# A change to a kernel

A Trainium2 kernel in Tile for eight cores. Each change is traced through the code before it is run; then its result is given, and at the end why.

## The inputs

From the reference program:

~~~python
kernel_name = 'mk_sandwich_d1_jaxref_r2_cc0a2e'
_drawn_inputs = setup_float32
def setup_float32(seed: int=0):
    np.random.seed(seed)
    _w = jnp.asarray
    def _L0_attn_setup():
        import jax, jax.numpy as jnp
        import numpy as np
        B, S, D = (8, 1024, 512)
        key = jax.random.key(0)
        x = jax.random.normal(key, (B, S, D), dtype=jnp.float32)
        return {'x': x}
    _L0_attn_in = _L0_attn_setup()
    def _L0_ffn_setup():
        import jax, jax.numpy as jnp
        import numpy as np
        NUM_EXPERTS = 8
        TOP_K = 2
        D_MODEL = 512
        EXPERT_CAP = 256
        B, S = (4, 1024)
        key = jax.random.key(0)
        ks = jax.random.split(key, 4)
        scale = 1.0 / np.sqrt(D_MODEL)
        x = jax.random.normal(ks[0], (B, S, D_MODEL), dtype=jnp.float32)
        gate_w = jax.random.normal(ks[1], (D_MODEL, NUM_EXPERTS), dtype=jnp.float32) * scale
        w1 = jax.random.normal(ks[2], (NUM_EXPERTS, D_MODEL, EXPERT_CAP), dtype=jnp.float32) * scale
        b1 = jnp.zeros((NUM_EXPERTS, EXPERT_CAP), dtype=jnp.float32)
        w2 = jax.random.normal(ks[3], (NUM_EXPERTS, EXPERT_CAP, D_MODEL), dtype=jnp.float32) * (1.0 / np.sqrt(EXPERT_CAP))
        b2 = jnp.zeros((NUM_EXPERTS, D_MODEL), dtype=jnp.float32)
        return {'x': x, 'gate_w': gate_w, 'w1': w1, 'b1': b1, 'w2': w2, 'b2': b2}
    _L0_ffn_in = _L0_ffn_setup()
    _d = {'L0_attn_x': _L0_attn_in['x'], 'L0_ffn_gate_w': _L0_ffn_in['gate_w'], 'L0_ffn_w1': _L0_ffn_in['w1'], 'L0_ffn_b1': _L0_ffn_in['b1'], 'L0_ffn_w2': _L0_ffn_in['w2'], 'L0_ffn_b2': _L0_ffn_in['b2']}
    _x0 = _d['L0_attn_x']
    _d['L0_attn_x'] = jax.random.normal(jax.random.fold_in(jax.random.key(0), 1), (8, 1024, 512), dtype=_x0.dtype)
    del _x0
    return _d
def setup_float32(seed=0):
    import zlib
    import numpy as np
    out = dict(_drawn_inputs(seed))
    spreads = {'L0_ffn_b1': (0.0, 0.1), 'L0_ffn_b2': (0.0, 0.1)}
    factors = {}
    for name, (base, spread) in spreads.items():
        noise = np.random.default_rng([zlib.crc32(name.encode()), seed]).standard_normal(out[name].shape)
        drawn = base * np.exp(spread * noise) if base else spread * noise
        out[name] = jnp.asarray(drawn.astype(out[name].dtype))
    for name, factor in factors.items():
        out[name] = (out[name] * factor).astype(out[name].dtype)
    return out
def setup_inputs():
    return {k: jnp.asarray(v).astype(jnp.bfloat16) for k, v in setup_float32(0).items()}
~~~

## The kernel

This version passes the check below.

~~~python
import contextlib
import concourse.bass as bass
from concourse import mybir
from concourse.libnrt import (
    PhysicalAddress,
    get_dma_mask_from_physical,
    logical_to_physical_core_id,
)
from concourse.masks import make_identity
ACT = mybir.ActivationFunctionType
ALU = mybir.AluOpType
AX = mybir.AxisListType
ET = mybir.EngineType
BF = mybir.dt.bfloat16
F32 = mybir.dt.float32
I32 = mybir.dt.int32
U32 = mybir.dt.uint32
EPS = 1e-5
NE = 8
D = 512
NT = 8
def input_shard_spec():
    return {"L0_attn_x": (("core_a", "core_b", "hbm"), None, None)}
def kernel(tc, ins, outs):
    nc = tc.nc
    x, gw = ins["L0_attn_x"], ins["L0_ffn_gate_w"]
    w1, b1, w2, b2 = ins["L0_ffn_w1"], ins["L0_ffn_b1"], ins["L0_ffn_w2"], ins["L0_ffn_b2"]
    out = outs[0]
    V, A, G, T, S = nc.vector, nc.scalar, nc.gpsimd, nc.tensor, nc.sync
    groups = [[0, 1], [2, 3, 4], [5, 6, 7]]
    onchip = (0, 2)
    group_of = {i: n for n, g in enumerate(groups) for i in g}
    CAP = [128 * len(g) for g in groups]
    with (
        tc.tile_pool(name="const", bufs=1) as cp,
        tc.tile_pool(name="big", bufs=1) as bp,
        tc.tile_pool(name="work", bufs=3) as wp,
        tc.tile_pool(name="small", bufs=4) as sp,
        tc.tile_pool(name="dram", bufs=1, space=bass.MemoryType.DRAM) as dp,
        tc.psum_pool(name="ps1", bufs=1) as ps1,
        contextlib.ExitStack() as pools,
    ):
        recv = bp.tile([128, 7, NT, D], BF, name="recv")
        xs = bp.tile([128, NT, D], BF, name="xs")
        gws = cp.tile([128, 4, NE], BF, name="gws")
        b1s = cp.tile([128, NE, 2], BF, name="b1s")
        w1s = bp.tile([128, NE * 1024], BF, name="w1s")
        w2s = bp.tile([128, NE * 1024], BF, name="w2s")
        b2B = bp.tile([128, NE * D], BF, name="b2B")
        xg = [dp.tile([NE * c, D], BF, name=f"xg{g}") for g, c in enumerate(CAP)]
        yg = [dp.tile([NE * c, D], BF, name=f"yg{g}") for g, c in enumerate(CAP)]
        zt = cp.tile([128, D], BF, name="zt")
        G.memset(zt[:], 0.0)
        for t in range(NT):
            S.dma_start(out=xs[:, t, :], in_=x[0, t * 128:(t + 1) * 128, :])
        with nc.allow_non_contiguous_dma("small weights"):
            S.dma_start(out=gws[:], in_=gw.rearrange("(k p) e -> p k e", p=128))
            S.dma_start(out=b1s[:], in_=b1.rearrange("e (c p) -> p e c", p=128))
        x1 = bp.tile([128, NT, D], F32, name="x1")
        xT = x1[:, 0:4].rearrange("p a b -> p (a b)").bitcast(BF).rearrange("p (k t) -> p k t", k=4)
        for h in range(2):
            S.dma_start_transpose(out=xT[:, :, h * 512:(h + 1) * 512], in_=x[0, h * 512:(h + 1) * 512, :])
        def zero(g):
            S.dma_start(out=xg[g][0:1024, :].rearrange("(p r) d -> p r d", p=128),
                        in_=zt[:].unsqueeze(1).to_broadcast([128, 8, D]))
        for g in range(3):
            zero(g)
        for e in range(NE):
            S.dma_start(out=w1s[:, e * 1024:(e + 1) * 1024].rearrange("p (k h) -> p k h", k=4),
                        in_=w1[e].rearrange("(k p) h -> p k h", p=128))
        for e in range(NE):
            S.dma_start(out=w2s[:, e * 1024:(e + 1) * 1024].rearrange("p (c d) -> p c d", c=2),
                        in_=w2[e].rearrange("(c p) d -> p c d", p=128))
        S.dma_start(out=b2B[:], in_=b2[:, :].flatten().partition_broadcast(128))
        ident = cp.tile([128, 128], BF, name="ident")
        make_identity(nc, ident[:])
        neg_half = cp.tile([128, 8], F32, name="neg_half")
        G.memset(neg_half[:], -0.5)
        ones_b = cp.tile([128, 128], BF, name="ones_b")
        G.memset(ones_b[:], 1.0)
        xnT = bp.tile([128, 4, 1024], BF, name="xnT")
        P = bp.tile([128, NT, 1024], BF, name="P")
        vhi = bp.tile([128, NT, D], BF, name="vhi")
        xth = xnT[:].rearrange("p k (a b) -> p (k a) b", a=2)
        ob = vhi
        mv0 = cp.tile([128, NT, 2], F32, name="mv0")
        r0 = cp.tile([128, NT], F32, name="r0")
        nb0 = cp.tile([128, NT], F32, name="nb0")
        xG = cp.tile([128, NT, NE], F32, name="xG")
        vG = cp.tile([128, NT, 2, NE], BF, name="vG")
        banks = [ps1.tile([128, 512], F32, name=f"bank{i}") for i in range(2)]
        turns = {"t": 0, "m": 0, "s": 0, "c": 0}
        def tp_turn(bank=None):
            turns["t"] += 1
            b = bank if bank is not None else turns["t"] % 2
            o = turns["t"] // 2 % 2 * 256 if bank is None else 0
            v = banks[b][:, o:o + 256]
            return v.bitcast(BF).rearrange("p (k c) -> p k c", k=4)
        def h_turn():
            turns["m"] += 1
            o = turns["m"] // 2 % 2 * 256
            return banks[turns["m"] % 2][:, o:o + 256].rearrange("p (a b) -> p a b", b=128)
        def m_turn(n, w, bank=None):
            if bank is not None:
                turns["c"] += 1
                o = 256 + turns["c"] % 8 * 32
                return banks[bank][:, o:o + n * w].rearrange("p (a b) -> p a b", b=w)
            turns["s"] += 1
            o = turns["s"] // 2 % 8 * 64
            return banks[turns["s"] % 2][:, o:o + n * w].rearrange("p (a b) -> p a b", b=w)
        def stats(mv, src):
            st = sp.tile([128, 6], F32, name="st")
            V.bn_stats(st[:], src)
            V.bn_aggr(mv, st[:])
        def norm_pair(t0):
            p2 = slice(t0, t0 + 2)
            V.scalar_tensor_tensor(nb0[:, p2], mv0[:, p2, 0], -1.0, r0[:, p2], ALU.mult, ALU.mult)
            for t in (t0, t0 + 1):
                xn = wp.tile([128, D], BF, name="xn")
                if t % 2 == 0:
                    V.tensor_scalar(xn[:], xs[:, t, :], mv0[:, t, 0:1], r0[:, t:t + 1], ALU.subtract, ALU.mult)
                else:
                    A.activation(xn[:], xs[:, t, :], ACT.Identity, bias=nb0[:, t:t + 1], scale=r0[:, t:t + 1])
                tp = tp_turn()
                for k in range(4):
                    T.transpose(tp[:, k, :], xn[:, k * 128:(k + 1) * 128], ident[:])
                A.copy(xnT[:, :, t * 128:(t + 1) * 128], tp)
        with tc.manual_schedule(engines={ET.DVE}):
            for t0 in range(0, NT, 2):
                for t in (t0, t0 + 1):
                    stats(mv0[:, t, :], xs[:, t, :])
                ve = sp.tile([128, 2], F32, name="ve")
                G.tensor_scalar(ve[:], mv0[:, t0:t0 + 2, 1], EPS, None, ALU.add)
                G.tensor_tensor(r0[:, t0:t0 + 2], ve[:], neg_half[:, 0:2], ALU.pow)
                if t0 >= 2:
                    norm_pair(t0 - 2)
            norm_pair(NT - 2)
        upper = cp.tile([128, 128], BF, name="upper")
        G.affine_select(upper[:], ones_b[:], pattern=[[1, 128]], compare_op=ALU.is_gt, fill=0.0,
                        base=0, channel_multiplier=-1)
        iota8 = cp.tile([128, NE], F32, name="iota8")
        G.iota(iota8[:], pattern=[[1, NE]], base=0, channel_multiplier=0,
               allow_small_or_imprecise_dtypes=True)
        row = cp.tile([128, 1], F32, name="row")
        G.iota(row[:], pattern=[[1, 1]], base=-128, channel_multiplier=1, allow_small_or_imprecise_dtypes=True)
        b1f = cp.tile([128, NE * 2], F32, name="b1f")
        G.tensor_copy(b1f[:], b1s[:].rearrange("p e c -> p (e c)"))
        gmp = m_turn(1, NE)[:, 0]
        for k in range(4):
            T.matmul(gmp, lhsT=ones_b[:], rhs=gws[:, k, :], start=(k == 0), stop=(k == 3))
        gm = cp.tile([128, NE], F32, name="gm")
        V.tensor_scalar(gm[:], gmp, 1.0 / D, None, ALU.mult)
        gc = cp.tile([128, 4, NE], F32, name="gc")
        V.tensor_tensor(gc[:], gws[:], gm[:].unsqueeze(1).to_broadcast([128, 4, NE]), ALU.subtract)
        gcb = cp.tile([128, 4, 2, NE], BF, name="gcb")
        V.tensor_copy(gcb[:, :, 0, :], gc[:])
        V.tensor_tensor(gcb[:, :, 1, :], gc[:], gcb[:, :, 0, :], ALU.subtract)
        scores_pool = contextlib.ExitStack()
        ps2 = scores_pool.enter_context(tc.psum_pool(name="ps2", bufs=3))
        for j in range(NT):
            s = ps2.tile([128, 2, 512], F32, name="s")
            mh = sp.tile([128, 2], F32, name="mh")
            for h in range(2):
                for k in range(4):
                    T.matmul(s[:, h, :], lhsT=xnT[:, k, j * 128:(j + 1) * 128],
                             rhs=xnT[:, k, h * 512:(h + 1) * 512], start=(k == 0), stop=(k == 3))
                V.reduce_max(mh[:, h:h + 1], s[:, h, :], axis=AX.X, negate=True)
            nm = sp.tile([128, 1], F32, name="nm")
            V.tensor_tensor(nm[:], mh[:, 0:1], mh[:, 1:2], ALU.min)
            sm = sp.tile([128, 1], F32, name="sm")
            A.activation(P[:, j, :], s[:].rearrange("p a b -> p (a b)"), ACT.Exp, bias=nm[:], accum_out=sm[:])
            a = sp.tile([128, 1], F32, name="a")
            V.reciprocal(a[:], sm[:])
            V.tensor_mul(a[:], a[:], r0[:, j:j + 1])
            eng = G if j < 5 else V
            eng.tensor_scalar(vhi[:, j, :], xs[:, j, :], mv0[:, j, 0:1], a[:], ALU.subtract, ALU.mult)
            xgp = m_turn(1, NE)[:, 0]
            for k in range(4):
                for hl in range(2):
                    T.matmul(xgp, lhsT=xT[:, k, j * 128:(j + 1) * 128], rhs=gcb[:, k, hl, :],
                             start=(k == 0 and hl == 0), stop=(k == 3 and hl == 1))
            V.tensor_copy(xG[:, j, :], xgp)
            vg = sp.tile([128, NE], F32, name="vg")
            V.tensor_scalar(vg[:], xG[:, j, :], a[:], None, ALU.mult)
            V.tensor_copy(vG[:, j, 0, :], vg[:])
            V.tensor_tensor(vG[:, j, 1, :], vg[:], vG[:, j, 0, :], ALU.subtract)
        scores_pool.close()
        ps3 = pools.enter_context(tc.psum_pool(name="ps3", bufs=5))
        banks.append(pools.enter_context(tc.psum_pool(name="ps4", bufs=1)).tile([128, 512], F32, name="bank2"))
        nmx = cp.tile([128, NT], F32, name="nmx")
        V.tensor_scalar(nmx[:], mv0[:, :, 0], -1.0, None, ALU.mult)
        tws = cp.tile([128, NT], F32, name="tws")
        tw2 = cp.tile([128, NT], F32, name="tw2")
        xslot = cp.tile([128, NT, 2], U32, name="xslot")
        pos = cp.tile([128, NT, 2], F32, name="pos")
        idf = cp.tile([128, NT, 2], F32, name="idf")
        selb = cp.tile([128, NT, NE], BF, name="selb")
        val = cp.tile([128, NT, NE], BF, name="val")
        oh = cp.tile([128, NT, 2, NE], BF, name="oh")
        mxs = cp.tile([128, NT, 8], F32, name="mxs")
        r2s = cp.tile([128, NT], F32, name="r2s")
        ctx = {}
        def context_mm(i0, j_outer=False):
            c = [ps3.tile([128, D], F32, name="c") for _ in range(2)]
            m = m_turn(2, NE)
            def gate(q):
                sl = slice((i0 + q) * 128, (i0 + q + 1) * 128)
                for j in range(NT):
                    for hl in range(2):
                        T.matmul(m[:, q, :], lhsT=P[:, j, sl], rhs=vG[:, j, hl, :],
                                 start=(j == 0 and hl == 0), stop=(j == NT - 1 and hl == 1))
            def main(q, j):
                sl = slice((i0 + q) * 128, (i0 + q + 1) * 128)
                T.matmul(c[q][:], lhsT=P[:, j, sl], rhs=vhi[:, j, :], start=(j == 0), stop=(j == NT - 1))
            if j_outer:
                for j in range(NT):
                    main(0, j)
                    main(1, j)
                gate(0)
                gate(1)
            else:
                for q in range(2):
                    for j in range(NT):
                        main(q, j)
                    gate(q)
            ctx[i0] = [c, m, sp.tile([128, 2], F32, name="vc"), sp.tile([128, 2], F32, name="rc"),
                       sp.tile([128, 2], F32, name="ss"), sp.tile([128, 2], F32, name="nbc")]
        def context_v(i0, q):
            c, m, vc, r, ss, nb = ctx[i0]
            sq = wp.tile([128, D], BF, name="sq", bufs=2)
            A.activation(sq[:], c[q][:], ACT.Square, accum_out=vc[:, q:q + 1])
        def context_r(i0):
            c, m, vc, r, ss, nb = ctx[i0]
            G.tensor_scalar(vc[:], vc[:], 1.0 / D, EPS, ALU.mult, ALU.add)
            G.tensor_tensor(r[:], vc[:], neg_half[:, 0:2], ALU.pow)
            if i0 == 6:
                mS = sp.tile([128, 2, NE], F32, name="mS", bufs=1)
                A.copy(mS[:], m)
                ctx[i0][1] = mS
        def context_x(i0):
            c, m, vc, r, ss, nb = ctx[i0]
            for q in range(2):
                i = i0 + q
                V.scalar_tensor_tensor(x1[:, i, :], c[q][:], r[:, q:q + 1], xs[:, i, :], ALU.mult, ALU.add)
                sq = wp.tile([128, D], BF, name="sq", bufs=2)
                A.activation(sq[:], x1[:, i, :], ACT.Square, bias=nmx[:, i:i + 1], accum_out=ss[:, q:q + 1])
        def context_r2(i0):
            c, m, vc, r, ss, nb = ctx[i0]
            p2 = slice(i0, i0 + 2)
            G.tensor_scalar(ss[:], ss[:], 1.0 / D, EPS, ALU.mult, ALU.add)
            r2 = r2s[:, p2]
            G.tensor_tensor(r2, ss[:], neg_half[:, 0:2], ALU.pow)
            G.tensor_tensor(nb[:], nmx[:, p2], r2, ALU.mult)
        def context_n(i0):
            nb = ctx[i0][5]
            for q in range(2):
                A.activation(xth[:, i0 + q, :], x1[:, i0 + q, :], ACT.Identity, bias=nb[:, q:q + 1],
                             scale=r2s[:, i0 + q:i0 + q + 1])
        def context_g(i0):
            c, m, vc, r, ss, nb = ctx[i0]
            p2 = slice(i0, i0 + 2)
            lg = sp.tile([128, 2, NE], F32, name="lg")
            ix = sp.tile([128, 2, 8], U32, name="ix")
            for q in range(2):
                V.scalar_tensor_tensor(lg[:, q, :], m[:, q, :], r[:, q:q + 1], xG[:, i0 + q, :], ALU.mult, ALU.add)
            for q in range(2):
                V.max(mxs[:, i0 + q, :], lg[:, q, :])
            for q in range(2):
                V.max_index(ix[:, q, :], mxs[:, i0 + q, :], lg[:, q, :])
            V.tensor_copy(idf[:, p2], ix[:, :, 0:2])
            o = oh[:, p2]
            V.tensor_tensor(o.rearrange("p a b e -> p (a b) e"), iota8[:].unsqueeze(1).to_broadcast([128, 4, NE]),
                            idf[:, p2].rearrange("p a b -> p (a b)").unsqueeze(2).to_broadcast([128, 4, NE]),
                            ALU.is_equal)
            V.tensor_tensor(selb[:, p2, :], o[:, :, 0, :], o[:, :, 1, :], ALU.add)
        pres = {}
        def count_before(tiles):
            pre = m_turn(len(tiles), NE, 2)
            for q, i in enumerate(tiles):
                g = groups[group_of[i]]
                T.matmul(pre[:, q, :], lhsT=upper[:], rhs=selb[:, i, :], start=True, stop=(i == g[0]))
                for u in g[:g.index(i)]:
                    T.matmul(pre[:, q, :], lhsT=ones_b[:], rhs=selb[:, u, :], start=False, stop=(u == i - 1))
            pres[tiles[0]] = pre
        def slots(tiles):
            n, i0, pre = len(tiles), tiles[0], pres.pop(tiles[0])
            pt = slice(i0, i0 + n)
            V.scalar_tensor_tensor(val[:, pt], selb[:, pt], -128.0, pre, ALU.mult, ALU.add)
            pr = sp.tile([128, 2, 2, NE], F32, name="pr")
            for k in range(2):
                V.tensor_tensor(pr[:, 0:n, k, :], oh[:, pt, k, :], pre, ALU.mult)
            V.reduce_sum(pos[:, pt].rearrange("p a b -> p (a b)"),
                         pr[:, 0:n].rearrange("p a b e -> p (a b) e"), axis=AX.X)
            pi = sp.tile([128, 2, 2], I32, name="pi")
            V.tensor_copy(pi[:, 0:n], pos[:, pt])
            xf = sp.tile([128, 2, 2], F32, name="xf")
            V.scalar_tensor_tensor(xf[:, 0:n], idf[:, pt], 128.0, pos[:, pt], ALU.mult, ALU.add)
            V.tensor_scalar(pi[:, 0:n], pi[:, 0:n], 7, None, ALU.arith_shift_right)
            V.scalar_tensor_tensor(xslot[:, pt], pi[:, 0:n], 896.0, xf[:, 0:n], ALU.mult, ALU.add)
        scat = [[] for _ in groups]
        def scatter(i):
            gi = group_of[i]
            for k in range(2):
                ins_ = G.indirect_dma_start(
                    out=xg[gi][:, :], out_offset=bass.IndirectOffsetOnAxis(ap=xslot[:, i, k:k + 1], axis=0),
                    in_=xth[:, i, :], in_offset=None)
                for prev in scat[gi]:
                    tc.declare_no_dep(ins_.ins, prev.ins, reason="scatters write disjoint rows")
                scat[gi].append(ins_)
        dmx = cp.tile([128, NT, 8], F32, name="dmx")
        es = cp.tile([128, NT, 8], F32, name="es")
        def gate_probs(t0, t1):
            n = t1 - t0
            d = dmx[:, t0:t1]
            V.tensor_tensor(d, mxs[:, t0:t1], mxs[:, t0:t1, 0:1].to_broadcast([128, n, 8]), ALU.subtract)
            V.tensor_tensor(d, d, r2s[:, t0:t1].unsqueeze(2).to_broadcast([128, n, 8]), ALU.mult)
            A.activation(d, d, ACT.Tanh, scale=0.5)
            e = es[:, t0:t1]
            V.tensor_scalar(e, d, -1.0, 1.0, ALU.mult, ALU.add)
            V.reciprocal(e, e)
            V.scalar_tensor_tensor(e, d, 1.0, e, ALU.add, ALU.mult)
        def token_weights(t0, t1):
            se = sp.tile([128, NT], F32, name="se", bufs=1)
            V.reduce_sum(se[:, t0:t1], es[:, t0:t1], axis=AX.X)
            V.reciprocal(se[:, t0:t1], se[:, t0:t1])
            V.tensor_add(tws[:, t0:t1], es[:, t0:t1, 0], es[:, t0:t1, 1])
            V.tensor_mul(tws[:, t0:t1], tws[:, t0:t1], se[:, t0:t1])
            V.tensor_mul(tw2[:, t0:t1], tws[:, t0:t1], tws[:, t0:t1])
        state = {}
        xbs = {}
        ysbs = {}
        Pt = P[:].rearrange("p a b -> p (a b)")
        Q = 4
        xs0 = bp.tile([128, 2 * Q * D], BF, name="xs0")
        xst = [xs0[:], Pt[:, 0:2 * Q * D], Pt[:, 2 * Q * D:4 * Q * D]]
        def fetch(gi, h):
            xb = xst[gi][:, h * Q * D:(h + 1) * Q * D].rearrange("p (k t) -> p k t", k=4)
            S.dma_start_transpose(out=xb, in_=xg[gi][h * 512:(h + 1) * 512, :])
            for q in range(Q):
                xbs[gi, h * Q + q] = xb[:, :, q * 128:(q + 1) * 128]
        def stage_h(gi, b):
            xb = xbs.pop((gi, b))
            h = h_turn()
            for c2 in range(2):
                for k in range(4):
                    o = b * 1024 + k * 256 + c2 * 128
                    T.matmul(h[:, c2, :], lhsT=w1s[:, o:o + 128], rhs=xb[:, k, :], start=(k == 0), stop=(k == 3))
            hT = wp.tile([128, 2, 128], BF, name="hT")
            for c2 in range(2):
                A.activation(hT[:, c2, :], h[:, c2, :], ACT.Gelu, bias=b1f[:, b * 2 + c2:b * 2 + c2 + 1])
            state[gi, b] = hT
        def stage_y(gi, b):
            hT = state.pop((gi, b))
            q = b % 2
            y = ps3.tile([128, D], F32, name="c")
            if gi in onchip:
                ysb = yall[:, b, :]
            else:
                if q == 0:
                    ysbs[gi, b // 2] = wp.tile([128, 2, D], BF, name="ysb", bufs=2)
                ysb = ysbs[gi, b // 2][:, q, :]
            for c2 in range(2):
                o = b * 1024 + c2 * 512
                T.matmul(y[:], lhsT=hT[:, c2, :], rhs=w2s[:, o:o + 512], start=(c2 == 0), stop=(c2 == 1))
            V.tensor_tensor(ysb, y[:], b2B[:, b * 512:(b + 1) * 512], ALU.add)
            if q == 1 and gi not in onchip:
                stores.append((gi, b))
        stores = []
        yall = bp.tile([128, NE, D], BF, name="yall")
        selT = {}
        def select(i):
            bs = wp.tile([128, NE, 128], BF, name="bs", bufs=2)
            for h in range(2):
                bc = ps3.tile([128, 4, 128], F32, name="c")
                for e in range(4):
                    T.matmul(bc[:, e, :], lhsT=val[:, i, h * 4 + e:h * 4 + e + 1].to_broadcast([128, 128]),
                             rhs=ident[:], start=True, stop=True)
                A.copy(bs[:, h * 4:h * 4 + 4, :], bc[:])
            st = wp.tile([128, NE, 128], BF, name="selT")
            V.tensor_scalar(st[:], bs[:], row[:], None, ALU.is_equal)
            selT[i] = st
        def combine_pe(i):
            st = selT.pop(i)
            f = ps3.tile([128, D], F32, name="c")
            for e in range(NE):
                T.matmul(f[:], lhsT=st[:, e, :], rhs=yall[:, e, :], start=(e == 0), stop=(e == NE - 1))
            finish_a(i, f)
        def store():
            gi, b = stores.pop(0)
            A.dma_start(out=yg[gi][(b - 1) * 128:(b + 1) * 128, :].rearrange("(q p) d -> p q d", p=128),
                        in_=ysbs.pop((gi, b // 2))[:])
        fin = {}
        def finish_a(i, f):
            mv = sp.tile([128, 2], F32, name="mvf")
            stats(mv[:], f[:])
            q = sp.tile([128, 1], F32, name="q")
            V.tensor_scalar(q[:], mv[:, 1:2], tw2[:, i:i + 1], EPS, ALU.mult, ALU.add)
            rr = sp.tile([128, 1], F32, name="rr")
            G.tensor_tensor(rr[:], q[:], neg_half[:, 0:1], ALU.pow)
            G.tensor_tensor(rr[:], rr[:], tws[:, i:i + 1], ALU.mult)
            fin[i] = f, mv, rr
        def finish_b(i):
            f, mv, rr = fin.pop(i)
            cc = sp.tile([128, 1], F32, name="cc")
            V.tensor_tensor(cc[:], mv[:, 0:1], rr[:], ALU.mult)
            g = wp.tile([128, D], F32, name="g", bufs=1)
            V.tensor_scalar(g[:], f[:], rr[:], cc[:], ALU.mult, ALU.subtract)
            V.tensor_tensor(ob[:, i, :], g[:], x1[:, i, :], ALU.add)
        gathered = {}
        def gather(i):
            gi = group_of[i]
            ys = []
            for k in range(2):
                yk = wp.tile([128, D], BF, name=f"y{k}")
                G.indirect_dma_start(
                    out=yk[:], out_offset=None, in_=yg[gi][:, :],
                    in_offset=bass.IndirectOffsetOnAxis(ap=xslot[:, i, k:k + 1], axis=0))
                ys.append(yk)
            gathered[i] = ys
        def combine(i):
            ys = gathered.pop(i)
            f = wp.tile([128, D], BF, name="f", bufs=2)
            V.tensor_add(f[:], ys[0][:], ys[1][:])
            finish_a(i, f)
        started = []
        def root_of(arm):
            rank = arm.logical % 8
            return rank, logical_to_physical_core_id(arm.logical - rank, arm.node_id_4, trn_type="TRN2")
        def enter():
            cc = stack.enter_context(
                tc.collective(replica_groups=[list(range(8))], shared_outs=[recv[:]], sems=NT))
            started.append(cc)
        def send(tiles):
            cc = started[0]
            for arm in tc.SwitchCoreId([ET.Pool], n=128):
                rank, root = root_of(arm)
                if rank == 0 and len(started) == 1:
                    cc.wait_entry_barrier(synchronizes=[recv[:]])
                elif rank:
                    pa = PhysicalAddress.from_phys(root, node_id=arm.node_id_4)
                    for t in tiles:
                        cc.remote_dma(recv[:, rank - 1, t, :], ob[:, t, :], remote_sem=cc.sems[t],
                                      pid=pa.pnc, routing_id=pa.rid,
                                      dma_engine_mask=get_dma_mask_from_physical(arm.pa.phys, root))
            started.append(1)
        def collect(tiles):
            cc = started[0]
            for arm in tc.SwitchCoreId([ET.Pool, ET.SP], n=128):
                rank, root = root_of(arm)
                if rank == 0:
                    inc = 0
                    for r in range(1, 8):
                        ph = logical_to_physical_core_id(arm.logical + r, arm.node_id_4, trn_type="TRN2")
                        inc += bin(get_dma_mask_from_physical(ph, root)).count("1")
                    for t in tiles:
                        S.dma_start(out=out[0, t * 128:(t + 1) * 128, :], in_=ob[:, t, :])
                        cc.wait_inc(cc.sems[t], inc, acquire=[recv[:, :, t, :]])
                        S.dma_start(
                            out=out[1:8, t * 128:(t + 1) * 128, :].rearrange("r p d -> p r d"),
                            in_=recv[:, :, t, :])
        items = [(g, b) for g in range(len(groups)) for b in range(NE)]
        N = len(items)
        def do(*calls):
            return [(lambda f=f, a=a: f(*a)) for f, *a in calls]
        hooks = {1: do((context_n, 4), (scatter, 4), (scatter, 5), (context_g, 6)),
                 2: do((context_x, 6), (fetch, 1, 0), (fetch, 1, 1)),
                 4: do((context_r2, 6)),
                 5: do((count_before, [6, 7]), (slots, [6, 7]), (context_n, 6), (scatter, 6), (scatter, 7)),
                 6: do((gate_probs, 0, 8), (token_weights, 0, 8)),
                 7: do((select, 0)),
                 8: do((select, 1), (fetch, 2, 0), (fetch, 2, 1)),
                 10: do((combine_pe, 0)),
                 11: do((combine_pe, 1)),
                 13: do((finish_b, 0)),
                 14: do((finish_b, 1)),
                 16: do((enter,), (send, [0]), (send, [1]), (collect, [0])),
                 18: do((gather, 2), (gather, 3), (gather, 4), (collect, [1])),
                 19: do((select, 5)),
                 20: do((select, 6)),
                 21: do((select, 7)),
                 N: do((combine, 2)),
                 N + 1: do((combine, 3), (finish_b, 2), (send, [2]))}
        with contextlib.ExitStack() as stack:
            stack.enter_context(tc.manual_schedule(engines={ET.PE, ET.Pool, ET.SP, ET.DVE, ET.Activation}))
            context_mm(0, True)
            context_v(0, 0)
            context_v(0, 1)
            context_r(0)
            context_g(0)
            context_mm(2)
            context_v(2, 0)
            context_x(0)
            context_v(2, 1)
            count_before([0, 1])
            slots([0, 1])
            context_r2(0)
            context_r(2)
            context_n(0)
            scatter(0)
            scatter(1)
            fetch(0, 0)
            fetch(0, 1)
            context_g(2)
            context_mm(4)
            context_v(4, 0)
            context_x(2)
            context_v(4, 1)
            count_before([2, 3])
            slots([2, 3])
            context_r2(2)
            context_r(4)
            context_n(2)
            scatter(2)
            scatter(3)
            context_g(4)
            context_mm(6)
            context_v(6, 0)
            context_x(4)
            context_v(6, 1)
            count_before([4, 5])
            slots([4, 5])
            context_r2(4)
            context_r(6)
            for n in range(N + 2):
                if n < N:
                    stage_h(*items[n])
                if 1 <= n <= N:
                    stage_y(*items[n - 1])
                if NE + 3 <= n < 2 * NE + 3 and n % 2 == 1:
                    store()
                for h in hooks.get(n, ()):
                    h()
            combine_pe(5)
            collect([2])
            finish_b(3)
            send([3])
            combine(4)
            combine_pe(6)
            finish_b(5)
            send([5])
            finish_b(4)
            send([4])
            combine_pe(7)
            finish_b(6)
            send([6])
            finish_b(7)
            send([7])
            for i in (3, 5, 4, 6, 7):
                collect([i])
~~~

## The check

Each version is built for the chip and then run in the instruction-level simulator with its race detector on. The run must end, and the outputs must be finite and agree with the reference within bounds. A version can fail by a data race, a semaphore race, a deadlock, NaN or inf, wrong values, a read of memory that it has not written, or a refusal by the build. The simulator fills memory that was never written with NaN and refuses most reads of bytes that still belong to an earlier tile. Tile gives a tile its slot at its first write; tiles of one tag take their slots in the order in which the code first writes them, while other ready work may be reordered; a deadlock over slots is found when the kernel is built. The race detector takes semaphore waits and drains, with what follows from them, as order. Queue order serves between TensorE's matmuls and transposes, except in the row-tile case below; on another engine it does not order a compute instruction's write after an earlier compute instruction's read, whatever the distance. It also counts as data races, when nothing orders them, two engines on one PSUM bank and 32-partition quadrant, reads included; two matmuls from different row tiles of one tiling mode into one bank and quadrant; and two Pool instructions in which different Q7 cores both read or both write the same 16 partitions, the cores being counted from each operand's start partition. A wait on an engine's compute instruction covers its earlier compute instructions. Most reads of SBUF or PSUM bytes last written under another tensor's name are refused, padding included.

## Change 1, to the kernel above

~~~diff
--- before.py
+++ after.py
@@ -16,6 +16,7 @@
 I32 = mybir.dt.int32
 U32 = mybir.dt.uint32
 EPS = 1e-5
+LIMIT = 128
 NE = 8
 D = 512
 NT = 8
@@ -116,7 +117,7 @@
             p2 = slice(t0, t0 + 2)
             V.scalar_tensor_tensor(nb0[:, p2], mv0[:, p2, 0], -1.0, r0[:, p2], ALU.mult, ALU.mult)
             for t in (t0, t0 + 1):
-                xn = wp.tile([128, D], BF, name="xn")
+                xn = wp.tile([128, D], BF, name="y0")
                 if t % 2 == 0:
                     V.tensor_scalar(xn[:], xs[:, t, :], mv0[:, t, 0:1], r0[:, t:t + 1], ALU.subtract, ALU.mult)
                 else:
@@ -389,6 +390,59 @@
             gi, b = stores.pop(0)
             A.dma_start(out=yg[gi][(b - 1) * 128:(b + 1) * 128, :].rearrange("(q p) d -> p q d", p=128),
                         in_=ysbs.pop((gi, b // 2))[:])
+        over = {}
+        def count_all(gi):
+            cnt = m_turn(1, NE, 2)
+            g = groups[gi]
+            for u in g:
+                T.matmul(cnt[:, 0, :], lhsT=ones_b[:], rhs=selb[:, u, :], start=(u == g[0]), stop=(u == g[-1]))
+            top = sp.tile([128, 1], F32, name="top")
+            V.reduce_max(top[:], cnt[:, 0, :], axis=AX.X)
+            ti = cp.tile([128, 1], I32, name=f"top{gi}")
+            V.tensor_copy(ti[:], top[:])
+            over[gi] = ti
+        def load_all(gi):
+            _, vals = nc.values_load_multi_w_load_instructions(
+                over[gi][0:1, 0:1], engines=[ET.PE, ET.Activation, ET.DVE, ET.Pool], min_val=0, max_val=1024,
+                skip_runtime_bounds_check_because="a count of at most 384")
+            over[gi] = vals[0]
+        def mend(gi):
+            with tc.If(over[gi] > LIMIT):
+                for i in groups[gi]:
+                    dense_ffn(i)
+        def dense_ffn(i):
+            lo = banks[2][:, 0:256]
+            hi = banks[2][:, 256:512]
+            tp = lo.bitcast(BF).rearrange("p (k c) -> p k c", k=4)
+            for k in range(4):
+                T.transpose(tp[:, k, :], xth[:, i, k * 128:(k + 1) * 128], ident[:])
+            xd = cp.tile([128, 4, 128], BF, name=f"xd{i}", tag="xd")
+            V.tensor_copy(xd[:], tp)
+            sf = sp.tile([128, NE], F32, name="sf", bufs=1)
+            V.tensor_copy(sf[:], selb[:, i, :])
+            facc = wp.tile([128, D], F32, name="g", bufs=1)
+            V.memset(facc[:], 0.0)
+            for e in range(NE):
+                h = lo.rearrange("p (a b) -> p a b", b=128)
+                for c2 in range(2):
+                    for k in range(4):
+                        o = e * 1024 + k * 256 + c2 * 128
+                        T.matmul(h[:, c2, :], lhsT=w1s[:, o:o + 128], rhs=xd[:, k, :],
+                                 start=(k == 0), stop=(k == 3))
+                hT = cp.tile([128, 2, 128], BF, name="hd", tag="hd")
+                for c2 in range(2):
+                    A.activation(hT[:, c2, :], h[:, c2, :], ACT.Gelu, bias=b1f[:, e * 2 + c2:e * 2 + c2 + 1])
+                T.matmul(hi[:, 0:128], lhsT=selb[:, i, e:e + 1].to_broadcast([128, 128]), rhs=ident[:],
+                         start=True, stop=True)
+                V.tensor_tensor(hT[:], hT[:], hi[:, 0:128].unsqueeze(1).to_broadcast([128, 2, 128]), ALU.mult)
+                for q in range(2):
+                    for c2 in range(2):
+                        o = e * 1024 + c2 * 512 + q * 256
+                        T.matmul(hi, lhsT=hT[:, c2, :], rhs=w2s[:, o:o + 256], start=(c2 == 0), stop=(c2 == 1))
+                    V.tensor_tensor(facc[:, q * 256:(q + 1) * 256], facc[:, q * 256:(q + 1) * 256], hi, ALU.add)
+                V.scalar_tensor_tensor(facc[:], b2B[:, e * D:(e + 1) * D], sf[:, e:e + 1], facc[:], ALU.mult, ALU.add)
+            finish_a(i, facc)
+            finish_b(i)
         fin = {}
         def finish_a(i, f):
             mv = sp.tile([128, 2], F32, name="mvf")
@@ -403,7 +457,7 @@
             f, mv, rr = fin.pop(i)
             cc = sp.tile([128, 1], F32, name="cc")
             V.tensor_tensor(cc[:], mv[:, 0:1], rr[:], ALU.mult)
-            g = wp.tile([128, D], F32, name="g", bufs=1)
+            g = f if f.dtype == F32 else wp.tile([128, D], F32, name="g", bufs=1)
             V.tensor_scalar(g[:], f[:], rr[:], cc[:], ALU.mult, ALU.subtract)
             V.tensor_tensor(ob[:, i, :], g[:], x1[:, i, :], ALU.add)
         gathered = {}
@@ -471,15 +525,17 @@
                  8: do((select, 1), (fetch, 2, 0), (fetch, 2, 1)),
                  10: do((combine_pe, 0)),
                  11: do((combine_pe, 1)),
-                 13: do((finish_b, 0)),
-                 14: do((finish_b, 1)),
+                 9: do((count_all, 0), (count_all, 1), (count_all, 2), (load_all, 0)),
+                 13: do((finish_b, 0), (load_all, 1)),
+                 14: do((finish_b, 1), (load_all, 2)),
+                 15: do((mend, 0)),
                  16: do((enter,), (send, [0]), (send, [1]), (collect, [0])),
                  18: do((gather, 2), (gather, 3), (gather, 4), (collect, [1])),
                  19: do((select, 5)),
                  20: do((select, 6)),
                  21: do((select, 7)),
                  N: do((combine, 2)),
-                 N + 1: do((combine, 3), (finish_b, 2), (send, [2]))}
+                 N + 1: do((combine, 3), (finish_b, 2))}
         with contextlib.ExitStack() as stack:
             stack.enter_context(tc.manual_schedule(engines={ET.PE, ET.Pool, ET.SP, ET.DVE, ET.Activation}))
             context_mm(0, True)
@@ -530,20 +586,23 @@
                     store()
                 for h in hooks.get(n, ()):
                     h()
+            combine(4)
+            finish_b(3)
+            finish_b(4)
+            mend(1)
+            send([2])
+            send([3])
+            send([4])
+            collect([2])
             combine_pe(5)
-            collect([2])
-            finish_b(3)
-            send([3])
-            combine(4)
             combine_pe(6)
             finish_b(5)
-            send([5])
-            finish_b(4)
-            send([4])
             combine_pe(7)
             finish_b(6)
+            finish_b(7)
+            mend(2)
+            send([5])
             send([6])
-            finish_b(7)
             send([7])
-            for i in (3, 5, 4, 6, 7):
+            for i in range(3, 8):
                 collect([i])
~~~

### Trace

1. The diff in order.
   - `LIMIT = 128` is a new constant.
   - `xn` takes name `"y0"` in `wp`, the tag of the gather tiles.
   - `count_all` uses bank 2, `sp` tag `top` and `cp` tiles `top0..2`. `load_all` loads registers on PE, Activation, DVE and Pool.
   - `mend` and `dense_ffn` put a runtime `If` around a dense FFN: bank 2, `cp` tags `xd` and `hd`, `sp` tag `sf`, `wp` tag `g`, output `ob`.
   - `finish_b` reuses `f` as `g` when it is F32.
   - Hooks 9 and 15 are new. Hooks 13 and 14 gain loads, and hook N+1 loses `send([2])`.
   - The tail is reordered, with three `mend` calls in all.

2. Does `xn` under `y0` collide with the gathers? Both are `[128, 512]` BF, 1024 B, with `bufs=3`. Eight `xn` tiles are first written in `norm_pair`, then three `y0` tiles in `gather(2..4)`. Each `xn` is last read by its four transposes, which ran long before n=18. The gather's DMA fills its whole tile before `combine` reads it. Slot releases are ordinary, so this closes.

3. Space, in bytes per partition.
   - `big`: recv 57344, xs 8192, w1s and w2s 32768, b2B 8192, x1 16384, xnT 8192, P 16384, vhi 8192, xs0 8192, yall 8192, together 172032.
   - `work`: sq 2048, hT 1536, ysb 4096, bs 4096, selT 6144, g 2048, y0 3072, y1 3072, f 2048, together 28160.
   - `const`, padded to 32, is about 4576 before the change, plus 96 + 1024 + 512 = 6208. `small` is about 3456.
   - The sum is 209856, against 212992 for the roughly 208 KiB that the Trainium skill's SBUF page gives. The old kernel was about 211136, because the dropped `xn` tag frees 3072 and the additions take 1792. It shrinks.

4. `count_all` at n=9. `m_turn(1, NE, 2)` returns eight columns in the upper half of bank 2. `selb` for tiles 5 to 7 is written by `context_g(4)` and by `context_g(6)` at n=1, so every operand exists. The last use of `pre` was `slots([6, 7])` at n=5, so no accumulation group is open there. Could `start` on group 1 destroy group 0's count? It clears bits, not data, as the Trainium skill's PSUM page states, and group 0 has already stopped. DVE's `reduce_max` and PE's next matmul share the bank, and the dependency tracker serialises same-bank pairs within the one `bank2` tensor. Counts up to 384 are exact in F32, then cast to I32.

5. Register loads. `over[gi]` becomes a value on four engines. The body uses T (PE), V (DVE), A (Activation) and G (Pool, in `finish_a`), with no S call, so the engine list covers the body. Load 0 is at n=9 and its use at n=15; loads 1 and 2 are at n=13 and 14, used after the loop. `top{gi}` are three separate names, so no slot is recycled under a load. How the `If` treats SP is not printed; no SP work lies inside it.

6. `dense_ffn`, instruction by instruction.
   - Transposes put four 128x128 BF blocks in `lo` (256 F32 words = 512 BF), copied to `xd`. `xth[:, i]` was written by `context_n(i)` and nothing overwrites `xnT` later; the fetches overwrite `P`.
   - e=0: `h` is `[128, 2, 128]` in `lo`. c2=1 starts after c2=0 has stopped, so its bit clear harms nothing. `hT` is written by two Gelu activations. The mask matmul gives `out[m, n] = selb[n]`, and the product zeroes unselected tokens.
   - Each `hi` output is 256 columns, accumulated over c2 and then added to `facc`. DVE reads one PSUM input per instruction.
   - e=1: the second `hd` waits for the w2 matmuls of e=0, which PE issued earlier. e=7 has the same shape, so `bufs=1` forms no cycle.
   - `sf * b2B` adds the bias for selected experts. No Pool operand is in PSUM.

7. Nested slots. Is something live that the body must wait for? At `mend(0)`, n=15, `finish_b(0)` and `finish_b(1)` ran at n=13 and 14, so `fin` is empty. The body's `mvf`, `q`, `rr`, `cc` and `g` tiles open and close inside it. At `mend(1)`, `finish_b` 2, 3 and 4 are done; at `mend(2)`, 5, 6 and 7 are done. The first write of `facc` finds `g` free in each case. The pending `hT` of item 15 lies in `wp` tag `hT`, which the body leaves alone.

8. `finish_b` in place. For `combine_pe`, `f` is an F32 `c` tile in PSUM, so `V.tensor_scalar(g[:], f[:], ...)` reads and writes the same F32 words, which the PSUM page allows. `stats` read `f` earlier, and `cc` depends on `mv`. The following add has one PSUM input and one SBUF input (`x1`). The `c` slot frees after that add, where it formerly freed one instruction sooner; five slots exist. For tiles 2 to 4, `f` is BF, so a separate `g` is taken.

9. Tail order and tag `f` with `bufs=2`. The order is `combine(2)` at N, `combine(3)` then `finish_b(2)` at N+1, then `combine(4)`. The third `f` needs the first slot, last read by `finish_b(2)`'s `tensor_scalar`, which precedes it on DVE. After it come `finish_b(3)` and `finish_b(4)`. No cycle. Then `combine_pe(5)`, `combine_pe(6)`, `finish_b(5)`, `combine_pe(7)` hold at most two `c` tiles.

10. Could the moved sends deadlock against the collects? Non-root cores send tiles 0 to 7 without waiting on the root beyond entry. The root meets `collect([0])` and `collect([1])` at n=16 and 18, `collect([2])` after `send([4])`, then 3 to 7. Each waited increment comes from a core that does not wait for the root's later work. Each `sems[t]` keeps one stream per tile. Every `ob[:, t]` is final before `send([t])`: `mend(0)` at 15 before 16, `mend(1)` before 2 to 4, `mend(2)` before 5 to 7.

11. Values when the branch is skipped. The ordinary path leaves `ob` as before. A group without overflow has ranks 0 to 127, so at most 128 tokens per expert, and `> LIMIT` agrees with the 1024 fetched rows. An overflow in group 1 would read `yg` rows never stored, in the passing kernel as well; its passing implies none there. An overflow in groups 0 or 2 would only be recomputed densely.

12. Weighing. No step reached a race, a stale read, a slot cycle or an illegal operand. The riskiest new access is `dense_ffn`'s use of all of bank 2 inside a runtime branch; it closes because `slots([6, 7])` and `count_all` finish with that bank earlier and the same tensor carries the dependencies. Residual doubt rests on unprinted builder behaviour for `If` beside a collective. The forecast is that the version should pass.

Verdict before the run: it passes the check (chance of passing: 77 in 100).

### Result

The version passed the check.

## Why change 1 passed

A near version deadlocked:

~~~text
concourse.bass_interp.DeadlockException: Deadlock detected!
Tile mvf_2386 (needed by I-2389, InstBNStatsAggregate from kernel.py::115) is waiting for a slot of tag 'mvf' (without tag= or offset=, a tile's tag is its name) of pool 'small' (bufs=4); all of that tag's slots are held by mvf_2312, mvf_2341, mvf_2352, mvf_2375.
If the tiles on a line above must be live at the same time, raise bufs= for their tag or give some of them another tag.
Core 0, ins I-2391, InstTensorScalarPtr from kernel.py::451 deadlocked waiting for instruction I-2389, InstBNStatsAggregate from kernel.py::115 to complete in instruction I-2391
[cut]
~~~

From that version to this one:

~~~diff
--- before.py
+++ after.py
@@ -535,5 +535,6 @@
                  20: do((select, 6)),
                  21: do((select, 7)),
-                 }
+                 N: do((combine, 2)),
+                 N + 1: do((combine, 3), (finish_b, 2))}
         with contextlib.ExitStack() as stack:
             stack.enter_context(tc.manual_schedule(engines={ET.PE, ET.Pool, ET.SP, ET.DVE, ET.Activation}))
@@ -586,10 +587,4 @@
                 for h in hooks.get(n, ()):
                     h()
-            combine_pe(5)
-            combine(2)
-            combine_pe(6)
-            combine(3)
-            finish_b(2)
-            combine_pe(7)
             combine(4)
             finish_b(3)
@@ -600,5 +595,8 @@
             send([4])
             collect([2])
+            combine_pe(5)
+            combine_pe(6)
             finish_b(5)
+            combine_pe(7)
             finish_b(6)
             finish_b(7)
~~~

The place nearest to breaking is the DVE tail. `finish_a` first writes an `mvf` tile from `sp` (`bufs=4`), and only the read of `mv` in `finish_b` (for `cc`) lets it go. With DVE in `manual_schedule`, a `finish_b` written later cannot run first.

In the near version the order was `combine_pe(5)`, `combine(2)`, `combine_pe(6)`, `combine(3)`, `finish_b(2)`, `combine_pe(7)`, `combine(4)`, `finish_b(3)`. After `combine(3)` all four slots are held. `finish_b(2)` frees one and `combine_pe(7)` takes it. `combine(4)` then needs a fifth tile, while the first release that could help, `finish_b(3)`, stands behind it. The message names four holders and the waiting `mvf_2386`. By that order the holders are likely tokens 5, 6, 3 and 7, and the waiter token 4.

This version puts `combine(2)` at `N` and `combine(3)`, `finish_b(2)` at `N + 1`, and moves `combine_pe(5)` to `combine_pe(7)` behind `collect([2])`. The held sets are {2,3}, {3,4}, then none before `mend(1)`, then {5,6} and {6,7}: never more than two. The original kernel reached three, {5,4,6}, and stayed below four.

The rule, four slots for tag `mvf` with DVE in written order, comes from the code and the message. The near version gave no program, so it shows nothing about a chip. Which way each `If` went is not shown.

The trace in hindsight. The forecast was right. No step's conclusion is false. Step 6 is loose in one clause: `fetch(0, ...)` writes `xs0`, and only the fetches of groups 1 and 2 overwrite `P`; none of them touches `xnT`.

The tail was decided in step 9, but by counting tags `f` and `c`. It never counted `mvf` through the tail, the tag on which the near version hung; step 7 only noted that `fin` is clear before each `mend`, which implies the safe count there. The sum 209856 and the old 211136 both recompute.

Step 11 inferred from the original's pass that group 1 does not overflow. Step 5 left the `If` on SP unprinted, and step 12 left residual doubt on the builder. The pass settles that the `If` with a collective is accepted here. It does not show that `dense_ffn` executed.

To carry over. When finish steps are reordered under a manual schedule, count for each small tag the tiles opened by `finish_a` and not yet closed by `finish_b` at every point, against `bufs`, not only the large PSUM and work tiles.
